# A change to a kernel

A Trainium2 kernel in raw Bass for eight cores. Each change is traced through the code before it is run; then its result is given, and at the end why.

## The inputs

From the reference program:

~~~python
kernel_name = 'mk_seq_postln_d1_jaxref_1024_2b0b7f'
~~~

The reference program's inputs, by name, type and shape, before any split over the cores:

~~~text
L0_attn_x: float32 [4, 4096, 1024]
L0_attn_W_in: float32 [1024, 3072]
L0_attn_b_in: float32 [3072]
L0_attn_k0: float32 [1, 1024, 128]
L0_attn_k1: float32 [1, 1024, 128]
L0_attn_gamma: float32 [1024]
L0_attn_beta: float32 [1024]
L0_attn_W_out: float32 [1024, 1024]
L0_attn_b_out: float32 [1024]
L0_ffn_norm1_w: float32 [1024]
L0_ffn_w1: float32 [4096, 1024]
L0_ffn_act_scale: float32 [1]
L0_ffn_act_bias: float32 [1]
L0_ffn_norm2_w: float32 [4096]
L0_ffn_w2: float32 [1024, 4096]
~~~

## The kernel

This version passes the check below. Parts that the changes do not touch are left out, as marked.

~~~python
import numpy as np
import ml_dtypes
import concourse.bass as bass
import concourse.mybir as mybir
from concourse.bass_utils import run_bass_kernel_spmd
F32 = mybir.dt.float32
BF16 = mybir.dt.bfloat16
F16 = mybir.dt.float16
F8 = mybir.dt.float8e4
OP = mybir.AluOpType
ACT = mybir.ActivationFunctionType
AX = mybir.AxisListType.X
BFnp = ml_dtypes.bfloat16
D = 1024
OPROJ = 3072
HID = 4096
KS = 128
TILE = 128
NHALO = 2
NT = 16
NALL = NHALO + NT
NWELEM = float(HID * D)
_TRIG_NAMES = ("wf1a", "wf1b", "wf2a", "wf2b", "winv1", "nwinv1", "winv2",
               "mc", "mi", "mb")
def _phase_pair(phase_int, sgn):
    P = np.mod(phase_int, 256).astype(np.int64)
    S = np.asarray(sgn, np.float64).copy()
    quarter = (P % 64 == 0)
    v0 = np.select([P == 0, P == 64, P == 128, P == 192], [0.0, 1.0, 0.0, -1.0])
    S = np.where(quarter, S * v0, S)
    P = np.where(quarter, 64, P)
    return P.astype(np.float32), S.astype(np.float32)
def _host_consts():
    N = 256
# ... lines 35 to 37 left out
    def put(name, phase, sgn):
        P, S = _phase_pair(phase, np.broadcast_to(np.asarray(sgn, np.float64),
                                                  P0.shape))
        c["P_" + name] = P
        c["SGN_" + name] = S
# ... lines 43 to 75 left out
_CONST_SPECS = (("trig_p", [128, 1280], BF16), ("trig_s", [128, 1280], BF16),
                ("ones_sq", [128, 128], F32))
_ENGS = ("tensor", "vector", "scalar", "gpsimd", "sync")
_DMA_LANES = {"DS": 12, "DQ": 12}
_SEMS = (("T", "V", "S", "Q")
         + tuple(f"DS{i}" for i in range(_DMA_LANES["DS"]))
         + tuple(f"DQ{i}" for i in range(_DMA_LANES["DQ"])))
_INC = {"tensor": "T", "vector": "V", "scalar": "S", "gpsimd": "Q"}
class Sch:
    def __init__(self):
        self.ops = {e: [] for e in _ENGS}
        self.cnt = {s: 0 for s in _SEMS}
        self.lane = {"DS": 0, "DQ": 0}
    @staticmethod
    def _flat(toks):
        out = []
        def rec(d):
            if not d:
                return
            if isinstance(d, tuple) and len(d) == 2 and isinstance(d[0], str):
                out.append(d)
                return
            for x in d:
                rec(x)
        rec(tuple(toks))
        return tuple(out)
    def op(self, eng, fn, after=(), inc=True):
        sem = _INC[eng] if inc else None
        if sem:
            self.cnt[sem] += 1
        self.ops[eng].append((fn, self._flat(after), sem, 1))
        return (sem, self.cnt[sem]) if sem else None
    def dma(self, eng, out, in_, after=(), **kw):
        q = "DQ" if eng == "gpsimd" else "DS"
        sem = f"{q}{self.lane[q]}"
        self.lane[q] = (self.lane[q] + 1) % _DMA_LANES[q]
        after = self._flat(after)
        if self.cnt[sem] > 0:
            after = after + ((sem, self.cnt[sem]),)
        self.cnt[sem] += 16
        self.ops[eng].append((lambda e: e.dma_start(out=out, in_=in_, **kw), after, sem, 16))
        return (sem, self.cnt[sem])
    def everything(self):
        return tuple((s, v) for s, v in self.cnt.items() if v > 0)
    def replay(self, eng_name, e, sems):
        waited = {}
        for fn, after, sem, by in self.ops[eng_name]:
# ... lines 123 to 136 left out
    def __init__(self, nc):
        self.nc = nc
        self.base = (nc.sbuf_base + 31) // 32 * 32
        self.total = nc.sbuf_top - self.base
        self.cur = 0
    def alloc(self, name, shape, dtype):
        per_part = int(np.prod(shape[1:])) * mybir.dt.size(dtype)
        off = (self.cur + 31) // 32 * 32
        self.cur = off + per_part
        assert self.cur <= self.total, \
            f"SBUF arena overflow at {name}: {self.cur} > {self.total}"
        return self.nc.alloc_sbuf_tensor_at(name, shape, dtype,
                                            offset=self.base + off)
def build_nc():
    nc = bass.Bass("TRN2", target_bir_lowering=False)
    dram = {}
    def din(name, shape, dtype=F32):
        dram[name] = nc.dram_tensor(name, shape, dtype, kind="ExternalInput").ap()
        return dram[name]
# ... lines 156 to 159 left out
    b_in = din("b_in", [1, OPROJ])
# ... lines 161 to 173 left out
    out_d = nc.dram_tensor("out", [NT * TILE, D], F32, kind="ExternalOutput").ap()
    sc_xp = nc.dram_tensor("sc_xp", [NT * TILE, D], BF16, kind="Internal").ap()
    ar = Arena(nc)
    A = ar.alloc
    ones_sq = A("ones_sq", [128, 128], F32)
    trig = A("trig", [128, 7 * 128], BF16)
    hm_s = A("hm_s", [128, NHALO], F32)
    cc = A("cc", [128, 4], F32)
    asab = A("asab", [128, 2], F32)
    wsum = [A(f"wsum{i}", [128, 32], F32) for i in range(2)]
    wq = [A(f"wq{i}", [128, 4], F32) for i in range(2)]
    ln = {p: A("ln" + p, [128, 5 * NALL], F32) for p in "12"}
    xp_t = [A("xp0", [128, D], BF16)]
    stat = A("stat", [128, 8 * NT], F32)
    ch = A("ch", [128, 8 * 2 * NT], F32)
    mv3 = A("mv3", [128, 5 * NT], F32)
    bnst = A("bnst", [128, 24], F32)
    ss2 = A("ss2", [128, 4 * NT], F32)
    am2 = A("am2", [128, 4 * NT], F32)
    stg = [A(f"stg{i}", [128, 1024], F32) for i in range(3)]
    stg7 = A("stg7", [128, 1024], F32)
    o_wq1 = ar.cur
    wq1 = A("wq1", [128, 8 * HID], F8)
    o_wq2 = ar.cur
    wq2a = A("wq2a", [128, 16 * D], F8)
    o_free = ar.cur
    Wg = [A(f"Wg{g}", [128, 8 * D], BF16) for g in range(3)]
    Wo = A("Wo", [128, 8 * D], BF16)
    o_K = ar.cur
    Ktab = [[A(f"K{k}{n}", [128, D], BF16) for n in "CIB"] for k in range(2)]
    o_beff = ar.cur
    beff = [A(f"beff{g}", [128, D], BF16) for g in range(3)]
    bo = A("bo", [128, D], BF16)
    o_xr = ar.cur
    xr = [A(f"xr{i}", [128, D], F32) for i in range(4)]
    o_xn = ar.cur
    xn = [A(f"xn{i}", [128, D], BF16) for i in range(2)]
    xnT = [A(f"xnT{i}", [128, D], BF16) for i in range(3)]
    o_v = ar.cur
    v_b = [A(f"v{i}", [128, D], BF16) for i in range(2)]
    x1_b = A("x1b", [128, D], BF16)
    o_x2 = ar.cur
    x2_b = A("x2b", [128, D], BF16)
    o_y1 = ar.cur
    y1 = [A(f"y1_{i}", [128, D], BF16) for i in range(2)]
    y2 = A("y2", [128, D], BF16)
    y2T = A("y2T", [128, D], BF16)
    Pb = [A(f"Pb{i}", [128, D], BF16) for i in range(4)]
    xpo = A("xpo", [128, D], BF16)
    ar.cur = o_wq1
    wst = [A(f"wst{i}", [128, D], F32) for i in range(8)]
    ar.cur = o_wq2
    stg += [A(f"stg{i}", [128, 1024], F32) for i in range(3, 7)] + [stg7]
    ar.cur = o_free + 8 * D * 2
    tg = [A(f"tg{i}", [128, 1280], BF16) for i in range(2)]
    tg += [A(f"tg{i}", [128, 1280], F32) for i in range(2, 5)]
    ar.cur = o_x2
    trigk = A("trigk", [128, 3 * 128], F32)
    gamma_s = A("gamma_s", [128, 8], F32)
    beta_s = A("beta_s", [128, 8], F32)
    assert ar.cur <= o_x2 + D * 2
    ar.cur = o_free
    wq2b = A("wq2b", [128, 16 * D], F8)
    ar.cur = o_free + 8 * D
    t1 = [A("t1_0", [128, D], F32)]
    sqj = [A("sqj0", [128, D], BF16)]
    q16 = [A("q16_0", [128, D], F16)]
    assert ar.cur == o_free + 8 * D * 2
    t1.append(A("t1_1", [128, D], F32))
    sqj.append(A("sqj1", [128, D], BF16))
    q16 += [A(f"q16_{i}", [128, D], F16) for i in (1, 2)]
    xp_t += [A(f"xp{i}", [128, D], BF16) for i in (1, 2)]
    xq2o = [A("xq2o0", [128, D], BF16)]
    assert ar.cur == o_free + 16 * D * 2
    nw2r = A("nw2r", [128, HID], BF16)
    xq2o.append(A("xq2o1", [128, D], BF16))
    xq1T1 = A("xq1T1", [128, D], BF16)
    assert ar.cur <= o_free + 24 * D * 2
    ar.cur = o_K
    t2f = {2: A("t2f2", [128, D], F32)}
    ar.cur = o_K + 3 * D * 2
    t2f[3] = A("t2f3", [128, D], F32)
    ar.cur = o_beff
    t2f[0], t2f[1] = (A(f"t2f{i}", [128, D], F32) for i in range(2))
    ar.cur = o_xr + 2 * D * 4
    r1s = [A(f"r1s{i}", [128, D], F32) for i in range(2)]
    ar.cur = o_xn
    xq1 = A("xq1", [128, D], BF16)
    xq1T = [A("xq1T0", [128, D], BF16), xq1T1]
    nw1r = A("nw1r", [128, D], BF16)
    ar.cur = o_v
    xq2T = [A(f"xq2T{i}", [128, D], BF16) for i in range(4)]
    assert ar.cur == o_y1
    out_t = A("outb", [128, D], F32)
    sch = Sch()
    op, dma = sch.op, sch.dma
    from contextlib import ExitStack
    ctx = ExitStack()
    ps = [ctx.enter_context(nc.psum_tensor(f"ps{i}", [128, 1024], F32)) for i in range(4)]
    sems = {s: ctx.enter_context(nc.semaphore("sem_" + s)) for s in _SEMS}
    free = {}
    F = free.get
    turn = [0, 1, 2, 3]
    def rot():
        i = turn.pop(0)
        turn.append(i)
        return i, F(f"ps{i}")
    def half(i, h):
        return ps[i][:, h * 512:(h + 1) * 512]
    def act(out, in_, func, after=(), **kw):
        return op("scalar", lambda e: e.activation(out, in_, func, **kw), after)
    def tt(out, a, b, o, after=()):
        return op("vector", lambda e: e.tensor_tensor(out, a, b, o), after)
    def ts(out, a, s1, s2, o0, o1=None, after=()):
        if o1 is None:
            return op("vector", lambda e: e.tensor_scalar(out, a, s1, None, o0), after)
        return op("vector", lambda e: e.tensor_scalar(out, a, s1, s2, o0, o1), after)
    def stt(out, a, s, b, o0, o1, after=()):
        return op("vector", lambda e: e.scalar_tensor_tensor(out, a, s, b, o0, o1), after)
    def table(sid, after=()):
        op("scalar", lambda e: e.add_instruction(mybir.InstLoadActFuncSet(
            name=nc.get_next_instruction_name(), act_func_set_id=sid, ins=[], outs=[])),
           after, inc=False)
    from concourse.hw_specs import get_activation_tables
    sin_set = log_set = None
    for _i, _funcs in enumerate(get_activation_tables(nc.m.arch).values()):
        fs = set(_funcs)
        if sin_set is None and ACT.Sin in fs:
            sin_set = _i
        if log_set is None and {ACT.Identity, ACT.Square, ACT.Relu, ACT.Abs, ACT.Sign,
                                ACT.Ln, ACT.Exp}.issubset(fs):
            log_set = _i
    MAGIC = 12582912.0
    tok_c = None
    for i, val in enumerate((1e-5, 1e-8, -MAGIC)):
        tok_c = op("vector", (lambda i, val: lambda e: e.memset(cc[:, i:i + 1], val))(i, val))
    eps5, eps8, nmagic = (cc[:, i:i + 1] for i in range(3))
    def xsrc(j):
        return x_halo[j * TILE:(j + 1) * TILE, :] if j < NHALO else \
            x_own[(j - NHALO) * TILE:(j - NHALO + 1) * TILE, :]
    tok_x, tok_ln1, tok_xn, tok_xnT, tok_xadd = {}, {}, {}, {}, {}
    tok_v, tok_x1, tok_x2, tok_y1, tok_y2, tok_y2T = {}, {}, {}, {}, {}, {}
    tok_r, tok_ln2, tok_st, out_ps = {}, {}, {}, {}
    def xload(j):
        tok_x[j] = dma("sync", xr[j % 4][:], xsrc(j), (F(f"xr{j % 4}"),))
    tok_tp = dma("sync", tg[0][:], dram["c_trig_p"])
    tok_ts = dma("sync", tg[1][:], dram["c_trig_s"])
    tok_bt = dma("sync", beta_s[:], beta_t)
    tok_gm = dma("sync", gamma_s[:], gamma_t)
    tok_kT = [dma("sync", stg[3 + k_][:], kT_d[k_]) for k_ in range(2)]
    xload(0)
    xload(1)
    tok_ones = dma("sync", ones_sq[:], dram["c_ones_sq"])
    acc = stg[5:8]
    tok_bin = []
    for g in range(3):
        z = op("vector", (lambda g: lambda e: e.memset(acc[g][:], 0.0))(g))
        tok_bin.append(dma("sync", acc[g][0:1, :], b_in[:, g * D:(g + 1) * D], (z,)))
    tok_hm = dma("sync", hm_s[:], hm)
    tok_wst = [None] * 24
    def wst_load(p, after=()):
        g, c = divmod(p, 8)
        tok_wst[p] = dma("gpsimd", wst[p % 8][:],
                         W_in[c * 128:(c + 1) * 128, g * D:(g + 1) * D], after)
    for p in range(8):
# ... lines 339 to 345 left out
    def trig_sin():
        tP, tA, tB, tC = (tg[i][:] for i in (0, 2, 3, 4))
        k = ts(tA, tP, _chi, None, OP.mult, after=(tok_tp,))
        k = stt(tB, tP, _clo, tA, OP.mult, OP.add, (k,))
        k = ts(tA, tP, 128.5, None, OP.is_gt, after=(k,))
        k = stt(tC, tA, -_thi, tB, OP.mult, OP.add, (k,))
        k = stt(tB, tA, -_tlo, tC, OP.mult, OP.add, (k,))
        tok_trig["s"] = act(tC, tB, ACT.Sin, (k,))
        table(log_set)
    def trig_signs():
        k = tok_trig["s"]
        tok_trig["k"] = tt(trigk[:], tg[4][:, 896:1280], tg[1][:, 896:1280], OP.mult, (k, tok_ts))
        tok_trig["f"] = tt(trig[:], tg[4][:, 0:896], tg[1][:, 0:896], OP.mult)
        free["tg"] = tok_trig["f"]
    wf = {n: trig[:, i * 128:(i + 1) * 128] for i, n in enumerate(_TRIG_NAMES[:7])}
    km = [trigk[:, i * 128:(i + 1) * 128] for i in range(3)]
    def rsqrt(tmp, dst, src, n, eps, after):
        a = act(tmp, src, ACT.Ln, (after, tok_c), scale=1.0 / n, bias=eps)
        return act(dst, tmp, ACT.Exp, (a,), scale=-0.5)
    def ln_stats(pre, j, buf, sink, after):
        nmu, sq, lv, rs, nmr = (ln[pre][:, 5 * j + i:5 * j + i + 1] for i in range(5))
        a = act(sink[:], buf[:], ACT.Identity, after, scale=-1.0 / D, accum_out=nmu)
        b = act(sink[:], buf[:], ACT.Square, (a,), bias=nmu, accum_out=sq)
        b = rsqrt(lv, rs, sq, D, eps5, b)
        return act(nmr, nmu, ACT.Identity, (b,), scale=rs)
    def ln_norm(pre, j, buf, dst, tok):
        rs, nmr = ln[pre][:, 5 * j + 3:5 * j + 4], ln[pre][:, 5 * j + 4:5 * j + 5]
        return act(dst[:], buf[:], ACT.Identity, (tok,), scale=rs, bias=nmr)
    def ln1(j):
        t = ln_stats("1", j, xr[j % 4], xn[j % 2], (tok_x[j], F(f"xn{j % 2}")))
        tok_xn[j] = ln_norm("1", j, xr[j % 4], xn[j % 2], t)
        if j < NHALO:
            free[f"xr{j % 4}"] = tok_xn[j]
        tok_xnT[j] = dma("sync", xnT[j % 3][:].rearrange("p (j r) -> p j r", j=8), xn[j % 2][:],
                         (tok_xn[j], F(f"xnT{j % 3}")), transpose=True)
        free[f"xn{j % 2}"] = tok_xnT[j]
    tok_wg = [None] * 3
    tok_beff = [None] * 3
    tok_cast, tok_acc = [None] * 24, [None] * 24
    def refill(p):
        if p + 8 < 24 and tok_cast[p] and tok_acc[p]:
            wst_load(p + 8, (tok_cast[p], tok_acc[p]))
    def cast(p):
        g, c = divmod(p, 8)
        tok_cast[p] = tok_wg[g] = act(
            Wg[g][:, c * D:(c + 1) * D], wst[p % 8][:], ACT.Identity,
            (tok_wst[p], tok_gm, F("tg") if g else None), scale=gamma_s[:, c:c + 1])
        refill(p)
    def beta_sum(p):
        g, c = divmod(p, 8)
        w = wst[p % 8]
        tok_acc[p] = stt(acc[g][:], w[:], beta_s[:, c:c + 1], acc[g][:], OP.mult, OP.add,
                         (tok_wst[p], tok_acc[p - 1] if c else (tok_bt, tok_bin[g])))
        refill(p)
    def bias(g):
        i, fr = rot()
        mm = None
        for h in range(2):
            mm = op("tensor", (lambda h: lambda e: e.matmul(
                half(i, h), ones_sq[:], acc[g][:, h * 512:(h + 1) * 512], start=True,
                stop=True))(h), (fr, tok_acc[8 * g + 7], tok_ones), inc=(h == 1))
        tok_beff[g] = act(beff[g][:], ps[i][:], ACT.Identity, (mm,))
        free[f"ps{i}"] = tok_beff[g]
        free[f"stg{5 + g}"] = mm
        if g == 2:
            free["wst"] = (tok_cast[23], tok_acc[23])
            free["x2"] = (tok_K[0], tok_K[1], tok_cast[23], tok_acc[23])
    tok_K = [None, None]
    def filter_part(k_, n):
        i, fr = rot()
        mm = None
        for h in range(2):
            mm = op("tensor", (lambda h: lambda e: e.matmul(
                half(i, h), km[n], stg[3 + k_][:, h * 512:(h + 1) * 512],
                start=True, stop=True))(h), (fr, tok_trig["k"], tok_kT[k_]), inc=(h == 1))
        tok_K[k_] = op("vector", lambda e: e.tensor_copy(Ktab[k_][n][:], ps[i][:]), (mm,))
        free[f"ps{i}"] = tok_K[k_]
        free[f"stg{3 + k_}"] = mm
    def project(j, g):
        i, fr = rot()
        mm = None
        for h in range(2):
            for c in range(8):
                mm = op("tensor", (lambda h, c: lambda e: e.matmul(
                    half(i, h), xnT[j % 3][:, c * 128:(c + 1) * 128],
                    Wg[g][:, c * D + h * 512:c * D + (h + 1) * 512],
                    start=(c == 0), stop=(c == 7)))(h, c),
                    (tok_xnT[j], tok_wg[g], fr) if h == 0 and c == 0 else (),
                    inc=(h == 1 and c == 7))
        if g == (2 if j >= 2 else j):
            free[f"xnT{j % 3}"] = mm
        return i, mm
    v_ps = {}
    def proj_v(j, out=True):
        v_ps[j] = project(j, 0)
        if j == NALL - 1:
            free["Wg0"] = free["sqj0"] = free["t1_0"] = free["q16_0"] = v_ps[j][1]
        if out:
            proj_v_out(j)
    def proj_v_out(j):
        i, mm = v_ps[j]
        dst = v_b[j % 2]
        t = tt(dst[:], ps[i][:], beff[0][:], OP.add, (mm, tok_beff[0], F(f"v{j % 2}")))
        free[f"ps{i}"] = t
        if j < NHALO:
            t = ts(dst[:], dst[:], hm_s[:, j:j + 1], None, OP.mult, after=(t, tok_hm))
        tok_v[j] = t
    def proj_gate(j, g):
        i, mm = project(j, g)
        dst = (x1_b, x2_b)[g - 1]
        t = tt(dst[:], ps[i][:], beff[g][:], OP.add, (mm, tok_beff[g], F(f"x{g}")))
        free[f"ps{i}"] = t
        (tok_x1, tok_x2)[g - 1][j] = t
        if j == NALL - 1:
            seam(g, mm, t)
    def conv_fwd(k_, prev, cur, tp, tc):
        banks = []
        for a, b in (("wf1a", "wf1b"), ("wf2a", "wf2b")):
            i, fr = rot()
            mm = None
            for h in range(2):
                s = slice(h * 512, (h + 1) * 512)
                op("tensor", (lambda a, i, h, s: lambda e: e.matmul(
                    half(i, h), wf[a], prev[:, s], start=True, stop=False))(a, i, h, s),
                    (fr, tp, tok_trig["f"]), inc=False)
                mm = op("tensor", (lambda b, i, h, s: lambda e: e.matmul(
                    half(i, h), wf[b], cur[:, s], start=False, stop=True))(b, i, h, s),
                    (tc,), inc=(h == 1))
            banks.append((i, mm))
        return banks
    def conv_prod(k_, banks):
        toks = []
        for n, (re, tab) in enumerate(((0, 0), (0, 1), (1, 1), (1, 2))):
            i, mm = banks[re]
            toks.append(tt(Pb[n][:], ps[i][:], Ktab[k_][tab][:], OP.mult,
                           (mm, tok_K[k_], F(f"Pb{n}"))))
            free[f"ps{i}"] = toks[-1]
        free[f"K{k_}"] = toks[-1]
        return toks
    def conv_inv(toks):
        i, fr = rot()
        mm = None
        for n, w in enumerate(("winv1", "winv2", "nwinv1", "winv2")):
            for h in range(2):
                s = slice(h * 512, (h + 1) * 512)
                mm = op("tensor", (lambda n, w, h, s: lambda e: e.matmul(
                    half(i, h), wf[w], Pb[n][:, s], start=(n == 0), stop=(n == 3),
                    skip_group_check=True))(n, w, h, s),
                    (fr, toks[n]), inc=(n == 3 and h == 1))
        for n in range(4):
            free[f"Pb{n}"] = mm
        return i, mm
    def gate1(j, i, mm):
        tok_y1[j] = tt(y1[j % 2][:], ps[i][:], x1_b[:], OP.mult,
                       (mm, tok_x1[j], F(f"y1_{j % 2}")))
        free[f"ps{i}"] = tok_y1[j]
        free["x1"] = tok_y1[j]
    def gate2(j, i, mm):
        tok_y2[j] = tt(y2[:], ps[i][:], x2_b[:], OP.mult, (mm, tok_x2[j], F("y2")))
        free[f"ps{i}"] = tok_y2[j]
        free["x2"] = tok_y2[j]
        tok_y2T[j] = dma("sync", y2T[:].rearrange("p (j r) -> p j r", j=8), y2[:],
                         (tok_y2[j], F("y2T")), transpose=True)
        free["y2"] = tok_y2T[j]
    def project_out(j):
        i, fr = rot()
        mm = None
        for h in range(2):
            for c in range(8):
                mm = op("tensor", (lambda h, c: lambda e: e.matmul(
                    half(i, h), y2T[:, c * 128:(c + 1) * 128],
                    Wo[:, c * D + h * 512:c * D + (h + 1) * 512],
                    start=(c == 0), stop=(c == 7)))(h, c),
                    (tok_y2T[j], tok_wo, fr) if h == 0 and c == 0 else (),
                    inc=(h == 1 and c == 7))
        free["y2T"] = mm
        out_ps[j] = (i, mm)
    def residual(j):
        i, mm = out_ps[j]
        b = xr[j % 4]
        tok_r[j] = stt(b[:], b[:], 2.0, ps[i][:], OP.mult, OP.add, (mm, tok_xadd[j]))
        free[f"ps{i}"] = tok_r[j]
    def w_piece(w, n):
        if w == 0:
            c, dc = divmod(n, 8)
            return (w1_t[dc * 128:(dc + 1) * 128, c * 1024:(c + 1) * 1024],
                    wq1[:, dc * HID + c * 1024:dc * HID + (c + 1) * 1024])
        return (w2_t[n * 128:(n + 1) * 128, :],
                (wq2a, wq2b)[n // 16][:, (n % 16) * D:(n % 16 + 1) * D])
    jobs = [("sum", 0, n) for n in range(32)] + [("sum", 1, n) for n in range(8)]
    for n in range(24):
        jobs += [("round", 0, n), ("sum", 1, 8 + n)]
    jobs += [("round", 0, n) for n in range(24, 32)]
    jobs += [("round", 1, n) for n in range(32)]
    jbuf = [k % 8 for k in range(96)]
    for n in range(32):
        may = [0, 1, 2, 7] + [b for b in (4, 5, 6) if n < 4 * (b - 3)]
        jbuf.append(min(may, key=lambda b: max([-1] + [k for k, x in enumerate(jbuf) if x == b])))
    jnext = [None] * 128
    first = []
    seen = {}
    for k_, b_ in enumerate(jbuf):
        if b_ in seen:
            jnext[seen[b_]] = k_
        else:
            first.append(k_)
        seen[b_] = k_
    jload = [None] * 128
    tok_wsum = [[None] * 32, [None] * 32]
    tok_wqd = {}
    tok_scale = [None, None]
    njob = [0]
    def job_load(k_):
        kind, w, n = jobs[k_]
        b = jbuf[k_]
        jload[k_] = dma("gpsimd", stg[b][:], w_piece(w, n)[0], (F(f"stg{b}"),))
    tok_u = {}
    def whole(k_):
        kind, w, n = jobs[k_]
        if kind == "round" and k_ not in tok_u:
            assert tok_scale[w]
            b = stg[jbuf[k_]]
            tok_u[k_] = op("gpsimd", lambda e: e.tensor_scalar(
                b[:], b[:], wq[w][:, 1:2], MAGIC, OP.mult, OP.add), (jload[k_], tok_scale[w]))
    def work(count):
        for k_ in range(njob[0], min(128, njob[0] + count)):
            kind, w, n = jobs[k_]
            b = stg[jbuf[k_]]
            whole(k_)
            if k_ + 1 < 128:
                whole(k_ + 1)
            if kind == "sum":
                t = act(b[:], b[:], ACT.Abs, (jload[k_],), accum_out=wsum[w][:, n:n + 1])
                tok_wsum[w][n] = t
            else:
                dst = w_piece(w, n)[1]
                over = free["wst"] if w == 0 else F(f"stg{3 + n // 4}") if n < 16 else \
                    free["Wg0"] if n < 24 else free["q1_0"]
                t = act(dst, b[:], ACT.Sign, (tok_u[k_], tok_c, over), bias=nmagic,
                        saturate=False)
                tok_wqd[w, n] = t
            free[f"stg{jbuf[k_]}"] = t
            if jnext[k_] is not None:
                job_load(jnext[k_])
        njob[0] = min(128, njob[0] + count)
    def mean_a(w):
        free[f"tot{w}"] = op("vector", lambda e: e.reduce_sum(
            wq[w][:, 0:1], wsum[w][:], axis=AX), tuple(tok_wsum[w]))
    def mean_b(w):
        i, fr = rot()
        mm = op("tensor", lambda e: e.matmul(ps[i][:, 0:1], ones_sq[:], wq[w][:, 0:1],
                                             start=True, stop=True), (fr, free[f"tot{w}"]))
        t = ts(wq[w][:, 2:3], ps[i][:, 0:1], 1.0 / NWELEM, 1e-5, OP.mult, OP.max, (mm,))
        free[f"ps{i}"] = t
        tok_scale[w] = op("vector", lambda e: e.reciprocal(wq[w][:, 1:2], wq[w][:, 2:3]), (t,))
    def wdone(w):
        return tuple(tok_wqd[w, n] for n in range(32))
    def col(buf, n, t, i):
        return buf[:, n * t + i:n * t + i + 1]
    def round_to(dst, src, m_col, toks, h=None):
        if h is None:
            h = 1 + n16[0] % 2
            n16[0] += 1
        a = ts(q16[h][:], src, m_col, 1536.0, OP.mult, OP.add, (toks, F(f"q16_{h}")))
        free[f"q16_{h}"] = b = ts(dst[0][:], q16[h][:], -1536.0, None, OP.add,
                                  after=(a, F(dst[1])))
        return a, b
    def scales(t, pre, amax, w, rs_tok, amax_tok):
        lv, rs, c, ic, m, kk = (col(ch, 8, 2 * t + pre, i) for i in range(6))
        cts = ts(c, amax, rs, 1e-5, OP.mult, OP.max, (rs_tok, amax_tok))
        a = op("vector", lambda e: e.reciprocal(ic, c), (cts,))
        tm = ts(m, ic, rs, 127.0, OP.mult, OP.mult, (a,))
        tk = ts(kk, c, wq[w][:, 2:3], 1.0 / 127.0, OP.mult, OP.mult)
        return {"m": m, "tm": tm, "k": kk, "tk": tk}
# ... lines 620 to 622 left out
    def xp_load(t):
        U[t] = {"ld": dma("sync", xp_t[t % 3][:], sc_xp[t * TILE:(t + 1) * TILE, :],
                          (F(f"xp{t % 3}"), tok_st[t + NHALO]))}
    def quant1_act(t):
        d = U[t]
        k = min(t, 1)
        ss = col(stat, 8, t, 0)
        d["sq"] = free[f"sqj{k}"] = act(sqj[k][:], xp_t[t % 3][:], ACT.Square,
                                        (d["ld"], F(f"sqj{k}")), accum_out=ss)
        d["rs"] = rsqrt(col(ch, 8, 2 * t, 0), col(ch, 8, 2 * t, 1), ss, D, eps8, d["sq"])
    def quant1_dve(t):
        d = U[t]
        k = min(t, 1)
        am = col(stat, 8, t, 1)
        b = tt(t1[k][:], xp_t[t % 3][:], nw1r[:], OP.mult, (d["ld"], tok_nw1[0], F(f"t1_{k}")))
        c = op("vector", lambda e: e.reduce_max(am, t1[k][:], axis=AX,
                                                apply_absolute_value=True), (b,))
        d.update(scales(t, 0, am, 0, d["rs"], c))
        free[f"t1_{k}"], q = round_to((xq1, "xq1"), t1[k][:], d["m"], (d["tm"], b),
                                      0 if t == 0 else None)
        if t == 0:
            free["q1_0"] = (d["sq"], q)
        d["xT"] = dma("sync", xq1T[t % 2][:].rearrange("p (j r) -> p j r", j=8), xq1[:],
                      (q, F(f"xq1T{t % 2}")), transpose=True)
        free["xq1"] = d["xT"]
    def quant1(t):
        quant1_act(t)
        quant1_dve(t)
    def up_mm(t, c, i):
        d = U[t]
        mm = None
        for h in range(2):
            for dc in range(8):
                o = dc * HID + c * 1024 + h * 512
                mm = op("tensor", (lambda dc, h, o: lambda e: e.matmul(
                    half(i, h), xq1T[t % 2][:, dc * 128:(dc + 1) * 128], wq1[:, o:o + 512],
                    start=(dc == 0), stop=(dc == 7)))(dc, h, o),
                    (d["xT"], F(f"ps{i}"), wdone(0) if t == 0 and c == 0 else None)
                    if h == 0 and dc == 0 else (), inc=(h == 1 and dc == 7))
        if c == 3:
            free[f"xq1T{t % 2}"] = mm
        d[c] = (i, mm)
    def up_act(t, c):
        d = U[t]
        i, mm = d[c]
        r = r1s[c % 2]
        free[f"ps{i}"] = a = act(r[:], ps[i][:], ACT.Relu, (mm, d["tk"], F(f"r1s{c % 2}")),
                                 scale=d["k"])
        a = act(r[:], r[:], ACT.Square, (a,))
        a = act(t2f[c][:], r[:], ACT.Identity, (a, tok_as, tok_ab, F(f"t2f{c}")),
                scale=asab[:, 0:1], bias=asab[:, 1:2])
        a = act(sqj[1][:], t2f[c][:], ACT.Square, (a, F("sqj1")), accum_out=col(ss2, 4, t, c))
        free["sqj1"] = a
        d["a", c] = a
    def up_dve(t, c):
        a = U[t]["a", c]
        b = tt(t2f[c][:], t2f[c][:], nw2r[:, c * 1024:(c + 1) * 1024], OP.mult, (a, tok_nw2[0]))
        m = op("vector", lambda e: e.reduce_max(col(am2, 4, t, c), t2f[c][:], axis=AX,
                                                apply_absolute_value=True), (b,))
        e_ = Dn.setdefault(t, {"ss": [], "t": [], "am": [], "xT": []})
        e_["ss"].append(a)
        e_["t"].append(b)
        e_["am"].append(m)
    def up(t, c, i):
        up_mm(t, c, i)
        up_act(t, c)
        up_dve(t, c)
    def quant2(t):
        d = Dn[t]
        ss, am = col(stat, 8, t, 2), col(stat, 8, t, 3)
        a = op("vector", lambda e: e.reduce_sum(ss, ss2[:, 4 * t:4 * t + 4], axis=AX),
               tuple(d["ss"]))
        b = op("vector", lambda e: e.reduce_max(am, am2[:, 4 * t:4 * t + 4], axis=AX),
               tuple(d["am"]))
        a = rsqrt(col(ch, 8, 2 * t + 1, 0), col(ch, 8, 2 * t + 1, 1), ss, HID, eps8, a)
        d.update(scales(t, 1, am, 1, a, b))
    def round2(t, c):
        d = Dn[t]
        o = xq2o[c % 2]
        free[f"t2f{c}"], q = round_to((o, f"xq2o{c % 2}"), t2f[c][:], d["m"], (d["tm"], d["t"][c]))
        x = dma("sync", xq2T[c][:].rearrange("p (j r) -> p j r", j=8), o[:],
                (q, F(f"xq2T{c}")), transpose=True)
        free[f"xq2o{c % 2}"] = x
        d["xT"].append(x)
    def down(t, c):
        i = 2 + t % 2
        d = Dn[t]
        mm = None
        for h in range(2):
            for q in range(8):
                n = c * 8 + q
                o = (n % 16) * D + h * 512
                mm = op("tensor", (lambda q, n, h, o: lambda e: e.matmul(
# ... lines 716 to 718 left out
                    (d["xT"][c], F(f"ps{i}") if c == 0 else None, wdone(1) if t == 0 else None)
                    if h == 0 and q == 0 else (), inc=(h == 1 and q == 7))
        free[f"xq2T{c}"] = mm
        d["mm"] = mm
    def add_stats(t):
        d = Dn[t]
        i = 2 + t % 2
        a = stt(out_t[:], ps[i][:], d["k"], xp_t[t % 3][:], OP.mult, OP.add,
                (d["mm"], d["tk"], F("outb")))
        free[f"ps{i}"] = a
        free[f"xp{t % 3}"] = a
        bs = bnst[:, 12 * (t % 2):12 * (t % 2) + 12]
        for h in range(2):
            b = op("vector", (lambda h: lambda e: e.bn_stats(
                bs[:, h * 6:(h + 1) * 6], out_t[:, h * 512:(h + 1) * 512]))(h), (a,))
        b = op("vector", lambda e: e.bn_aggr(mv3[:, 5 * t:5 * t + 2], bs), (b,))
        d["mv"] = ts(mv3[:, 5 * t:5 * t + 1], mv3[:, 5 * t:5 * t + 1], -1.0, None, OP.mult,
                     after=(b,))
    def norm(t):
        nmu, var, lv, rs, nmr = (col(mv3, 5, t, i) for i in range(5))
        a = rsqrt(lv, rs, var, 1, eps5, Dn[t]["mv"])
        a = act(nmr, nmu, ACT.Identity, (a,), scale=rs)
        a = act(out_t[:], out_t[:], ACT.Identity, (a,), bias=nmr, scale=rs)
        free["outb"] = dma("sync", out_d[t * TILE:(t + 1) * TILE, :], out_t[:], (a,))
    def seam(g, mm, t):
        for b in (("t1_1", "sqj1", "q16_1", "q16_2", "xp1", "xp2", "xq2o0") if g == 1 else
                  ("xq2o1", "xq1T1")):
            free[b] = mm
        if g == 2:
            tok_nw2.append(dma("gpsimd", nw2r[:], nw2_r[0, :].partition_broadcast(128), (mm,)))
            free["t2f0"] = free["t2f1"] = (t, tok_xadd[NALL - 1])
    def ln2(j):
        t = ln_stats("2", j, xr[j % 4], xpo, (tok_r[j], F("xpo")))
        t = ln_norm("2", j, xr[j % 4], xpo, t)
        free[f"xr{j % 4}"] = t
        if j + 4 < NALL:
            xload(j + 4)
        tok_st[j] = dma("sync", sc_xp[(j - NHALO) * TILE:(j - NHALO + 1) * TILE, :], xpo[:], (t,))
        free["xpo"] = tok_st[j]
    def first_fwd(i):
        f1 = conv_fwd(0, v_b[(i - 1) % 2], v_b[i % 2], tok_v[i - 1], tok_v[i])
        free[f"v{(i + 1) % 2}"] = free["v"] = f1[1][1]
        return conv_prod(0, f1)
    def first_inv(i, p1):
        gate1(i, *conv_inv(p1))
    def bias_out(j):
        tok_xadd[j] = op("gpsimd", lambda e: e.tensor_tensor(
            xr[j % 4][:], xr[j % 4][:], bo[:], OP.add), (tok_xn[j], tok_boh))
    def step(i, w_a=0, w_b=0, mean=None):
        c2 = NHALO <= i - 1 < NALL
        c1 = i < NALL
        if c2:
            f2 = conv_fwd(1, y1[(i - 2) % 2], y1[(i - 1) % 2], tok_y1[i - 2], tok_y1[i - 1])
            free[f"y1_{i % 2}"] = f2[1][1]
        if i < NALL and NHALO <= i - 2:
            residual(i - 2)
        if mean is not None:
            mean_a(mean)
        if c2:
            p2 = conv_prod(1, f2)
        if i >= NALL and i - 2 < NALL:
            if i == NALL:
                up_dve(0, 0)
            residual(i - 2)
        if c1:
            proj_gate(i, 1)
        if i == NALL - 2:
            xp_load(0)
            tok_nw1.append(dma("gpsimd", nw1r[:], nw1_r[0, :].partition_broadcast(128),
                               (F("xnT0"),)))
        if i == NALL - 1:
            xp_load(1)
        if mean is not None:
            mean_b(mean)
        if i == NALL:
            up_mm(0, 1, rot()[0])
        if c2:
            gate2(i - 1, *conv_inv(p2))
        if i == NALL:
            quant1_dve(1)
            free["r1s1"] = F("xr3")
            free["t2f3"] = F("K1")
            up_act(0, 1)
            up_dve(0, 1)
            up_mm(0, 2, rot()[0])
            up_mm(0, 3, rot()[0])
        if NHALO <= i - 2 < NALL:
            ln2(i - 2)
        elif i == 3:
            xload(5)
        if i == NALL - 1:
            quant1_act(1)
        work(w_a)
        if i + 2 < NALL:
            ln1(i + 2)
        if c1:
            proj_gate(i, 2)
            p1 = first_fwd(i)
        if i + 1 < NALL:
            proj_v(i + 1)
        elif i == NALL - 1:
            free["r1s0"] = F("xr2")
            free["t2f2"] = F("K0")
            up_mm(0, 0, rot()[0])
            up_act(0, 0)
        if i == NALL - 2:
            quant1_act(0)
        work(w_b)
        if c1:
            first_inv(i, p1)
        if i + 1 < NALL:
            bias_out(i + 1)
        if i == NALL - 2:
            quant1_dve(0)
        elif i == NALL:
            up_act(0, 2)
            up_act(0, 3)
            up_dve(0, 2)
            up_dve(0, 3)
        if c2:
            project_out(i - 1)
    tok_nw1 = []
    def both(*ps_):
        for p in ps_:
            cast(p)
            beta_sum(p)
    table(sin_set)
# ... lines 846 to 849 left out
    beta_sum(1)
    trig_signs()
    filter_part(0, 0)
    both(2)
    filter_part(0, 1)
    ln1(0)
    both(3)
    filter_part(0, 2)
    both(4)
    filter_part(1, 0)
    ln1(1)
    both(5)
    filter_part(1, 1)
    both(6)
    filter_part(1, 2)
    both(7)
    xload(2)
    xload(3)
    proj_v(0, False)
    proj_v(1, False)
    bias(0)
    both(8, 9)
    proj_v_out(0)
    proj_v_out(1)
    both(10)
    ln1(2)
    both(11, 12)
    p1 = first_fwd(1)
    xload(4)
    both(13, 14)
    proj_v(2)
    both(15)
    ln1(3)
    bias(1)
    proj_gate(1, 1)
    both(16, 17)
    first_inv(1, p1)
    proj_gate(2, 1)
    both(18, 19)
    p1 = first_fwd(2)
    both(20, 21)
    proj_v(3)
    both(22, 23)
    ln1(4)
    first_inv(2, p1)
    for k_ in first[:4]:
        job_load(k_)
    tok_bo = dma("gpsimd", bo[:], b_out[0, :].partition_broadcast(128))
    tok_as = dma("sync", asab[:, 0:1], as_i[0, :].partition_broadcast(128))
    tok_ab = dma("sync", asab[:, 1:2], ab_i[0, :].partition_broadcast(128))
    tok_wo = tuple(dma("gpsimd", Wo[:, c * D:(c + 1) * D], W_out[c * 128:(c + 1) * 128, :])
                   for c in range(8))
    bias(2)
    proj_gate(2, 2)
    work(4)
    tok_boh = ts(bo[:], bo[:], 0.5, None, OP.mult, after=(tok_bo,))
    bias_out(2)
    bias_out(3)
    for k_ in first[4:]:
        job_load(k_)
    done_sum = [False, False]
    for i in range(3, NALL + 2):
        mean = None
        for w, last in ((0, 31), (1, 87)):
            if njob[0] > last and not done_sum[w]:
                mean, done_sum[w] = w, True
        if i <= 15:
            step(i, *((6, 2) if mean is None else (3, 5)), mean)
        elif i == 16:
            step(i, 4, 6, mean)
        elif i == 17:
            step(i, 3, 4, mean)
        elif i == 18:
            step(i, 3, 0, mean)
        else:
            step(i, 0, 0, mean)
    assert njob[0] == 128 and all(done_sum)
    for c in range(2):
        free[f"xq2T{c}"] = free["v"]
    free["xq2T2"], free["xq2T3"] = free["x1"], free["x2"]
    free["outb"] = (F("y1_0"), F("y1_1"))
    for s in range(1, NT + 2):
# ... lines 932 to 937 left out
            add_stats(o)
        if t + 1 < NT:
            xp_load(t + 1)
        if t < NT:
            up(t, 0, 0)
            up(t, 1, 1)
        if 0 <= o < NT:
            norm(o)
        if 0 <= p < NT:
            down(p, 0)
            round2(p, 3)
        if t + 1 < NT:
            quant1(t + 1)
# ... lines 951 to 960 left out
    with nc.Block() as block:
        @block.sync
        def _(e):
            sch.replay("sync", e, sems)
            for s, v in final:
                e.wait_ge(sems[s], v)
        @block.tensor
        def _(e):
            sch.replay("tensor", e, sems)
        @block.vector
        def _(e):
            sch.replay("vector", e, sems)
        @block.scalar
        def _(e):
            sch.replay("scalar", e, sems)
        @block.gpsimd
        def _(e):
            sch.replay("gpsimd", e, sems)
    ctx.close()
    return nc
def kernel(L0_attn_x, L0_attn_W_in, L0_attn_b_in, L0_attn_k0, L0_attn_k1,
# ... lines 982 to 985 left out
    B, T, _ = x.shape
# ... lines 987 to 1032 left out
~~~

## The check

Each version is built for the chip and then run in the instruction-level simulator with its race detector on. The run must end, and the outputs must be finite and agree with the reference within bounds. A version can fail by a data race, a semaphore race, a deadlock, NaN or inf, wrong values, a read of memory that it has not written, or a refusal by the build. The simulator fills memory that was never written with NaN and refuses most reads of bytes that still belong to an earlier tile.

## Change 1, to the kernel above

~~~diff
--- before.py
+++ after.py
@@ -191,7 +191,6 @@
     ss2 = A("ss2", [128, 4 * NT], F32)
     am2 = A("am2", [128, 4 * NT], F32)
     stg = [A(f"stg{i}", [128, 1024], F32) for i in range(3)]
-    stg7 = A("stg7", [128, 1024], F32)
     o_wq1 = ar.cur
     wq1 = A("wq1", [128, 8 * HID], F8)
     o_wq2 = ar.cur
@@ -205,7 +204,7 @@
     beff = [A(f"beff{g}", [128, D], BF16) for g in range(3)]
     bo = A("bo", [128, D], BF16)
     o_xr = ar.cur
-    xr = [A(f"xr{i}", [128, D], F32) for i in range(4)]
+    xr = [A(f"xr{i}", [128, D], F32) for i in range(5)]
     o_xn = ar.cur
     xn = [A(f"xn{i}", [128, D], BF16) for i in range(2)]
     xnT = [A(f"xnT{i}", [128, D], BF16) for i in range(3)]
@@ -223,7 +222,7 @@
     ar.cur = o_wq1
     wst = [A(f"wst{i}", [128, D], F32) for i in range(8)]
     ar.cur = o_wq2
-    stg += [A(f"stg{i}", [128, 1024], F32) for i in range(3, 7)] + [stg7]
+    stg += [A(f"stg{i}", [128, 1024], F32) for i in range(3, 7)]
     ar.cur = o_free + 8 * D * 2
     tg = [A(f"tg{i}", [128, 1280], BF16) for i in range(2)]
     tg += [A(f"tg{i}", [128, 1280], F32) for i in range(2, 5)]
@@ -255,8 +254,12 @@
     t2f[3] = A("t2f3", [128, D], F32)
     ar.cur = o_beff
     t2f[0], t2f[1] = (A(f"t2f{i}", [128, D], F32) for i in range(2))
-    ar.cur = o_xr + 2 * D * 4
-    r1s = [A(f"r1s{i}", [128, D], F32) for i in range(2)]
+    r1s = []
+    for i, k in enumerate((4, 0)):
+        ar.cur = o_xr + k * D * 4
+        r1s.append(A(f"r1s{i}", [128, D], F32))
+    ar.cur = o_xr + 3 * D * 4
+    stg.append(A("stg7", [128, 1024], F32))
     ar.cur = o_xn
     xq1 = A("xq1", [128, D], BF16)
     xq1T = [A("xq1T0", [128, D], BF16), xq1T1]
@@ -315,20 +318,20 @@
     tok_v, tok_x1, tok_x2, tok_y1, tok_y2, tok_y2T = {}, {}, {}, {}, {}, {}
     tok_r, tok_ln2, tok_st, out_ps = {}, {}, {}, {}
     def xload(j):
-        tok_x[j] = dma("sync", xr[j % 4][:], xsrc(j), (F(f"xr{j % 4}"),))
-    tok_tp = dma("sync", tg[0][:], dram["c_trig_p"])
-    tok_ts = dma("sync", tg[1][:], dram["c_trig_s"])
+        tok_x[j] = dma("sync", xr[j % 5][:], xsrc(j), (F(f"xr{j % 5}"),))
     tok_bt = dma("sync", beta_s[:], beta_t)
     tok_gm = dma("sync", gamma_s[:], gamma_t)
+    tok_tp = dma("sync", tg[0][:], dram["c_trig_p"])
+    acc = (stg[0], stg[5], stg[6])
+    tok_bin = []
+    for g in range(3):
+        z = op("vector", (lambda g: lambda e: e.memset(acc[g][:], 0.0))(g))
+        tok_bin.append(dma("sync", acc[g][0:1, :], b_in[:, g * D:(g + 1) * D], (z,)))
+    tok_ts = dma("sync", tg[1][:], dram["c_trig_s"])
     tok_kT = [dma("sync", stg[3 + k_][:], kT_d[k_]) for k_ in range(2)]
     xload(0)
     xload(1)
     tok_ones = dma("sync", ones_sq[:], dram["c_ones_sq"])
-    acc = stg[5:8]
-    tok_bin = []
-    for g in range(3):
-        z = op("vector", (lambda g: lambda e: e.memset(acc[g][:], 0.0))(g))
-        tok_bin.append(dma("sync", acc[g][0:1, :], b_in[:, g * D:(g + 1) * D], (z,)))
     tok_hm = dma("sync", hm_s[:], hm)
     tok_wst = [None] * 24
     def wst_load(p, after=()):
@@ -362,21 +365,25 @@
     def rsqrt(tmp, dst, src, n, eps, after):
         a = act(tmp, src, ACT.Ln, (after, tok_c), scale=1.0 / n, bias=eps)
         return act(dst, tmp, ACT.Exp, (a,), scale=-0.5)
-    def ln_stats(pre, j, buf, sink, after):
+    def ln_parts(pre, j, buf, dst, sink, after):
         nmu, sq, lv, rs, nmr = (ln[pre][:, 5 * j + i:5 * j + i + 1] for i in range(5))
         a = act(sink[:], buf[:], ACT.Identity, after, scale=-1.0 / D, accum_out=nmu)
+        yield
         b = act(sink[:], buf[:], ACT.Square, (a,), bias=nmu, accum_out=sq)
+        yield
         b = rsqrt(lv, rs, sq, D, eps5, b)
-        return act(nmr, nmu, ACT.Identity, (b,), scale=rs)
-    def ln_norm(pre, j, buf, dst, tok):
-        rs, nmr = ln[pre][:, 5 * j + 3:5 * j + 4], ln[pre][:, 5 * j + 4:5 * j + 5]
-        return act(dst[:], buf[:], ACT.Identity, (tok,), scale=rs, bias=nmr)
-    def ln1(j):
-        t = ln_stats("1", j, xr[j % 4], xn[j % 2], (tok_x[j], F(f"xn{j % 2}")))
-        tok_xn[j] = ln_norm("1", j, xr[j % 4], xn[j % 2], t)
+        b = act(nmr, nmu, ACT.Identity, (b,), scale=rs)
+        yield act(dst[:], buf[:], ACT.Identity, (b,), scale=rs, bias=nmr)
+    def ln1(j, between=(0, 0)):
+        x, n, T = xr[j % 5], xn[j % 2], xnT[j % 3]
+        parts = ln_parts("1", j, x, n, n, (tok_x[j], F(f"xn{j % 2}")))
+        for k in between:
+            next(parts)
+            work(k)
+        tok_xn[j] = next(parts)
         if j < NHALO:
-            free[f"xr{j % 4}"] = tok_xn[j]
-        tok_xnT[j] = dma("sync", xnT[j % 3][:].rearrange("p (j r) -> p j r", j=8), xn[j % 2][:],
+            free[f"xr{j % 5}"] = tok_xn[j]
+        tok_xnT[j] = dma("sync", T[:].rearrange("p (j r) -> p j r", j=8), n[:],
                          (tok_xn[j], F(f"xnT{j % 3}")), transpose=True)
         free[f"xn{j % 2}"] = tok_xnT[j]
     tok_wg = [None] * 3
@@ -406,7 +413,7 @@
                 stop=True))(h), (fr, tok_acc[8 * g + 7], tok_ones), inc=(h == 1))
         tok_beff[g] = act(beff[g][:], ps[i][:], ACT.Identity, (mm,))
         free[f"ps{i}"] = tok_beff[g]
-        free[f"stg{5 + g}"] = mm
+        free[f"stg{(0, 5, 6)[g]}"] = mm
         if g == 2:
             free["wst"] = (tok_cast[23], tok_acc[23])
             free["x2"] = (tok_K[0], tok_K[1], tok_cast[23], tok_acc[23])
@@ -418,7 +425,7 @@
             mm = op("tensor", (lambda h: lambda e: e.matmul(
                 half(i, h), km[n], stg[3 + k_][:, h * 512:(h + 1) * 512],
                 start=True, stop=True))(h), (fr, tok_trig["k"], tok_kT[k_]), inc=(h == 1))
-        tok_K[k_] = op("vector", lambda e: e.tensor_copy(Ktab[k_][n][:], ps[i][:]), (mm,))
+        tok_K[k_] = act(Ktab[k_][n][:], ps[i][:], ACT.Identity, (mm,))
         free[f"ps{i}"] = tok_K[k_]
         free[f"stg{3 + k_}"] = mm
     def project(j, g):
@@ -522,7 +529,7 @@
         out_ps[j] = (i, mm)
     def residual(j):
         i, mm = out_ps[j]
-        b = xr[j % 4]
+        b = xr[j % 5]
         tok_r[j] = stt(b[:], b[:], 2.0, ps[i][:], OP.mult, OP.add, (mm, tok_xadd[j]))
         free[f"ps{i}"] = tok_r[j]
     def w_piece(w, n):
@@ -537,9 +544,10 @@
         jobs += [("round", 0, n), ("sum", 1, 8 + n)]
     jobs += [("round", 0, n) for n in range(24, 32)]
     jobs += [("round", 1, n) for n in range(32)]
-    jbuf = [k % 8 for k in range(96)]
+    ring = (1, 2, 3, 4, 0, 5, 6)
+    jbuf = [ring[k % 7] for k in range(96)]
     for n in range(32):
-        may = [0, 1, 2, 7] + [b for b in (4, 5, 6) if n < 4 * (b - 3)]
+        may = [0, 1, 2] + ([7] if n >= 17 else []) + [b for b in (4, 5, 6) if n < 4 * (b - 3)]
         jbuf.append(min(may, key=lambda b: max([-1] + [k for k, x in enumerate(jbuf) if x == b])))
     jnext = [None] * 128
     first = []
@@ -563,7 +571,7 @@
     def whole(k_):
         kind, w, n = jobs[k_]
         if kind == "round" and k_ not in tok_u:
-            assert tok_scale[w]
+            assert tok_scale[w] and jload[k_]
             b = stg[jbuf[k_]]
             tok_u[k_] = op("gpsimd", lambda e: e.tensor_scalar(
                 b[:], b[:], wq[w][:, 1:2], MAGIC, OP.mult, OP.add), (jload[k_], tok_scale[w]))
@@ -747,12 +755,15 @@
         if g == 2:
             tok_nw2.append(dma("gpsimd", nw2r[:], nw2_r[0, :].partition_broadcast(128), (mm,)))
             free["t2f0"] = free["t2f1"] = (t, tok_xadd[NALL - 1])
-    def ln2(j):
-        t = ln_stats("2", j, xr[j % 4], xpo, (tok_r[j], F("xpo")))
-        t = ln_norm("2", j, xr[j % 4], xpo, t)
-        free[f"xr{j % 4}"] = t
-        if j + 4 < NALL:
-            xload(j + 4)
+    def ln2(j, between=(0, 0)):
+        b = xr[j % 5]
+        parts = ln_parts("2", j, b, xpo, xpo, (tok_r[j], F("xpo")))
+        for k in between:
+            next(parts)
+            work(k)
+        free[f"xr{j % 5}"] = t = next(parts)
+        if j + 5 < NALL:
+            xload(j + 5)
         tok_st[j] = dma("sync", sc_xp[(j - NHALO) * TILE:(j - NHALO + 1) * TILE, :], xpo[:], (t,))
         free["xpo"] = tok_st[j]
     def first_fwd(i):
@@ -763,80 +774,81 @@
         gate1(i, *conv_inv(p1))
     def bias_out(j):
         tok_xadd[j] = op("gpsimd", lambda e: e.tensor_tensor(
-            xr[j % 4][:], xr[j % 4][:], bo[:], OP.add), (tok_xn[j], tok_boh))
-    def step(i, w_a=0, w_b=0, mean=None):
-        c2 = NHALO <= i - 1 < NALL
-        c1 = i < NALL
-        if c2:
-            f2 = conv_fwd(1, y1[(i - 2) % 2], y1[(i - 1) % 2], tok_y1[i - 2], tok_y1[i - 1])
-            free[f"y1_{i % 2}"] = f2[1][1]
-        if i < NALL and NHALO <= i - 2:
+            xr[j % 5][:], xr[j % 5][:], bo[:], OP.add), (tok_xn[j], tok_boh))
+    def step(i, mean=None):
+        f2 = conv_fwd(1, y1[(i - 2) % 2], y1[(i - 1) % 2], tok_y1[i - 2], tok_y1[i - 1])
+        free[f"y1_{i % 2}"] = f2[1][1]
+        if NHALO <= i - 2:
             residual(i - 2)
         if mean is not None:
             mean_a(mean)
-        if c2:
-            p2 = conv_prod(1, f2)
-        if i >= NALL and i - 2 < NALL:
-            if i == NALL:
-                up_dve(0, 0)
-            residual(i - 2)
-        if c1:
-            proj_gate(i, 1)
+        p2 = conv_prod(1, f2)
+        proj_gate(i, 1)
+        if mean is not None:
+            mean_b(mean)
         if i == NALL - 2:
             xp_load(0)
             tok_nw1.append(dma("gpsimd", nw1r[:], nw1_r[0, :].partition_broadcast(128),
                                (F("xnT0"),)))
+            free["stg7"] = F("xr3")
         if i == NALL - 1:
             xp_load(1)
-        if mean is not None:
-            mean_b(mean)
-        if i == NALL:
-            up_mm(0, 1, rot()[0])
-        if c2:
-            gate2(i - 1, *conv_inv(p2))
-        if i == NALL:
-            quant1_dve(1)
-            free["r1s1"] = F("xr3")
-            free["t2f3"] = F("K1")
-            up_act(0, 1)
-            up_dve(0, 1)
-            up_mm(0, 2, rot()[0])
-            up_mm(0, 3, rot()[0])
-        if NHALO <= i - 2 < NALL:
-            ln2(i - 2)
-        elif i == 3:
-            xload(5)
-        if i == NALL - 1:
-            quant1_act(1)
-        work(w_a)
+        gate2(i - 1, *conv_inv(p2))
+        if NHALO <= i - 2:
+            ln2(i - 2, (1, 1))
+        else:
+            work(2)
+        work(2)
         if i + 2 < NALL:
-            ln1(i + 2)
-        if c1:
-            proj_gate(i, 2)
-            p1 = first_fwd(i)
+            ln1(i + 2, (1, 1))
+        proj_gate(i, 2)
+        p1 = first_fwd(i)
         if i + 1 < NALL:
             proj_v(i + 1)
-        elif i == NALL - 1:
-            free["r1s0"] = F("xr2")
+            if i == NALL - 2:
+                quant1_act(0)
+                for k_ in first_late:
+                    job_load(k_)
+                work(6)
+            else:
+                work(2)
+        else:
+            free["r1s0"] = F("xr4")
+            free["r1s1"] = F("xr0")
             free["t2f2"] = F("K0")
             up_mm(0, 0, rot()[0])
+            quant1_act(1)
             up_act(0, 0)
-        if i == NALL - 2:
-            quant1_act(0)
-        work(w_b)
-        if c1:
-            first_inv(i, p1)
+            work(3)
+        first_inv(i, p1)
         if i + 1 < NALL:
             bias_out(i + 1)
         if i == NALL - 2:
             quant1_dve(0)
-        elif i == NALL:
-            up_act(0, 2)
-            up_act(0, 3)
-            up_dve(0, 2)
-            up_dve(0, 3)
-        if c2:
-            project_out(i - 1)
+        project_out(i - 1)
+    def last_step():
+        i = NALL
+        f2 = conv_fwd(1, y1[(i - 2) % 2], y1[(i - 1) % 2], tok_y1[i - 2], tok_y1[i - 1])
+        free[f"y1_{i % 2}"] = f2[1][1]
+        residual(i - 2)
+        p2 = conv_prod(1, f2)
+        free["t2f3"] = F("K1")
+        up_mm(0, 1, rot()[0])
+        up_act(0, 1)
+        gate2(i - 1, *conv_inv(p2))
+        quant1_dve(1)
+        up_dve(0, 0)
+        ln2(i - 2)
+        up_mm(0, 2, rot()[0])
+        up_act(0, 2)
+        up_dve(0, 1)
+        up_mm(0, 3, rot()[0])
+        up_act(0, 3)
+        project_out(i - 1)
+        work(3)
+        residual(i - 1)
+        up_dve(0, 2)
+        up_dve(0, 3)
     tok_nw1 = []
     def both(*ps_):
         for p in ps_:
@@ -853,45 +865,47 @@
     both(2)
     filter_part(0, 1)
     ln1(0)
+    xload(2)
     both(3)
     filter_part(0, 2)
     both(4)
     filter_part(1, 0)
     ln1(1)
+    xload(3)
     both(5)
     filter_part(1, 1)
     both(6)
     filter_part(1, 2)
     both(7)
-    xload(2)
-    xload(3)
     proj_v(0, False)
     proj_v(1, False)
     bias(0)
-    both(8, 9)
+    both(8)
     proj_v_out(0)
     proj_v_out(1)
-    both(10)
+    both(9)
     ln1(2)
-    both(11, 12)
+    xload(4)
+    both(10, 11)
     p1 = first_fwd(1)
-    xload(4)
-    both(13, 14)
+    both(12, 13)
     proj_v(2)
-    both(15)
     ln1(3)
+    xload(5)
+    xload(6)
+    both(14, 15)
     bias(1)
     proj_gate(1, 1)
     both(16, 17)
     first_inv(1, p1)
     proj_gate(2, 1)
     both(18, 19)
+    ln1(4)
     p1 = first_fwd(2)
     both(20, 21)
     proj_v(3)
+    first_inv(2, p1)
     both(22, 23)
-    ln1(4)
-    first_inv(2, p1)
     for k_ in first[:4]:
         job_load(k_)
     tok_bo = dma("gpsimd", bo[:], b_out[0, :].partition_broadcast(128))
@@ -905,24 +919,17 @@
     tok_boh = ts(bo[:], bo[:], 0.5, None, OP.mult, after=(tok_bo,))
     bias_out(2)
     bias_out(3)
-    for k_ in first[4:]:
+    first_late = [k_ for k_ in first if jbuf[k_] == 7]
+    for k_ in [k_ for k_ in first[4:] if k_ not in first_late]:
         job_load(k_)
     done_sum = [False, False]
-    for i in range(3, NALL + 2):
+    for i in range(3, NALL):
         mean = None
         for w, last in ((0, 31), (1, 87)):
             if njob[0] > last and not done_sum[w]:
                 mean, done_sum[w] = w, True
-        if i <= 15:
-            step(i, *((6, 2) if mean is None else (3, 5)), mean)
-        elif i == 16:
-            step(i, 4, 6, mean)
-        elif i == 17:
-            step(i, 3, 4, mean)
-        elif i == 18:
-            step(i, 3, 0, mean)
-        else:
-            step(i, 0, 0, mean)
+        step(i, mean)
+    last_step()
     assert njob[0] == 128 and all(done_sum)
     for c in range(2):
         free[f"xq2T{c}"] = free["v"]
@@ -941,6 +948,8 @@
         if t < NT:
             up(t, 0, 0)
             up(t, 1, 1)
+        if s == 1:
+            ln2(NALL - 1)
         if 0 <= o < NT:
             norm(o)
         if 0 <= p < NT:
~~~

### Trace

1. Hunks in order.
 - The separate `stg7` goes; `xr` grows to five slots.
 - `stg7` is allocated at `o_xr + 3*D*4`, `r1s0` at slot 4, `r1s1` at slot 0.
 - `acc` becomes stg 0, 5, 6; early sync loads are reordered.
 - `ln_stats`/`ln_norm` become the generator `ln_parts`, with `work` between its parts.
 - The K-table copy moves to ScalarE.
 - `jbuf` uses a ring of seven, with buffer 7 only for n>=17.
 - `step` is rewritten, `last_step` added, `ln2(17)` moved to s==1, and the preamble order changed.

2. Space. 4096 B leave with the old `stg7` and 4096 B arrive with `xr4`. `stg3..6` still fill the 16384 B of `wq2a`. The cursor is reset to `o_xn` after the new overlays, and `assert ar.cur == o_y1` still compares equal values. The peak is unchanged. `stg.append` makes it index 7.

3. Can the new order deadlock? Each token comes from an op already appended, and each engine replays its own list in append order, so append order is itself a legal schedule. The danger is therefore a token read from `free` or a dict too early, which can mean a race, a KeyError, an assert or a read of memory that it has not written. The rest hunts for that.

4. xr with five slots. `xload(2..4)` hit fresh slots. `xload(5)` waits `xr0` = `tok_xn[0]`, set by `ln1(0)`; `xload(6)` waits `tok_xn[1]`. Halo tiles get no `bias_out`, so ScalarE is their last reader. After that `ln2(j)` loads j+5: step 4 loads 7, used by `ln1(7)` in step 5. A middle trip: step 10 runs `ln2(8)`, loads 13 into slot 3, and `ln1(13)` comes in step 11. The last is `ln2(12)` in step 14 loading 17, with `ln1(17)` in step 15. Every load precedes its reader.

5. xnT and v in the preamble. `ln1(3)` needs xnT0, freed by `project(0,0)`. `ln1(4)` needs xnT1, freed by `proj_gate(1,1)`, which still stands before it. `ln1(5)` in step 3 needs xnT2 from `proj_gate(2,2)`, also earlier. `proj_v(2)` follows `first_fwd(1)` (frees v0) and `proj_v(3)` follows `first_fwd(2)` (frees v1). `proj_gate(2,1)` follows `first_inv(1)`, which frees x1. `bias(1)` follows piece 15 and `bias(2)` piece 23.

6. acc. Group 0 accumulates in stg0 and groups 1 and 2 in stg5, stg6; `free[f"stg{(0, 5, 6)[g]}"]` names the same three. `first[:4]` loads stg 1,2,3,4: two fresh, two freed by `filter_part`. stg 0,5,6 load after `bias(2)`. The memsets feed the bias-row DMAs through `(z,)`.

7. K tables on ScalarE. The source is PSUM fp32 and the output bf16 SBUF, a legal direction. Identity is in `log_set`, whose load precedes these ops. `conv_prod` waits `tok_K[k_]`, now an S count, and `free["x2"]` also carries it, covering `trigk`: each copy waits for the matmul that read it. Is only the last of three tokens enough? ScalarE is strict FIFO by the Trainium skill's TensorE page, and the last S count includes the earlier increments.

8. Job counts. Preamble 4. Step 3: 2+2+2+2 = 8; steps 4 to 15: 2+2+2+2 = 8 each. After step 15: 4+104 = 108. Step 16: 2+2+6 = 10, giving 118; step 17: 2+2+3 = 7, giving 125; `last_step` 3, giving 128. The final assert holds.

9. Means. After step 6 njob is 36, over 31, so mean 0 runs in step 7 before jobs 36..43; `whole(40)` finds `tok_scale[0]`. After step 13 njob is 92, over 87, so mean 1 runs in step 14 before jobs 92..99; `whole(96)` finds `tok_scale[1]`.

10. jbuf tail. Last ring uses: 5 at 89, 6 at 90, 1 at 91, 2 at 92, 3 at 93, 4 at 94, 0 at 95. Jobs 96 on take 5,6,1,2 | 0,5,6,1 | 2,0,6,1 | 2,0,1,2 | 0, then 7 at 113, 1, 2, 0, 7 and so on to 127. Does a round-1 write land on a live stg? n=0..3 overwrite stg3 (last 93), n=4..7 stg4 (94), n=8..11 stg5 (last job 101), n=12..15 stg6 (last 106). Each is finished and is named by `over`.

11. Late buffer 7. `first_late` is [113]. In step 16 the jobs before its load are 108..111, and `whole` reaches 112 only. Then job 113 is loaded and `work(6)` runs 112..117, so `assert ... jload[k_]` holds. Is xr3 dead? Its tiles are 3, 8, 13; `ln2(13)` ran in step 15, and `free["stg7"] = F("xr3")` in step 16 takes that token. No xload(18) exists. Residual and bias writes to slot 3 are upstream of that ScalarE token.

12. Other late destinations. n=16..23 are jobs 112..119 and need `free["Wg0"]`, set by `proj_v(17)` just before `work(6)`. n>=24 starts at job 120 in step 17 and needs `q1_0`, set by `quant1_dve(0)` at the end of step 16. `up_mm(0,0)` needs all round-0 jobs (below 96); njob is then 122.

13. r1s. `r1s0` over xr4: last tile 14, `ln2(14)` in step 16. `r1s1` over xr0: last tile 15, `ln2(15)` earlier in step 17. Tiles 16 and 17 live in slots 1 and 2, untouched by r1s or stg7, so delaying `ln2(17)` to s==1 is safe for its input. t2f0/1 wait `tok_xadd[17]` via `seam(2)`; t2f2 waits K0 after `first_fwd(17)`; t2f3 waits K1 after `conv_prod(1)`.

14. PSUM rotation at the end. Let `up_mm(0,0)` take bank pair a, `first_inv` a+1, `project_out(16)` a+2. In `last_step`, conv_fwd takes a+3 and a (freed by `up_act(0,0)`), `up_mm(0,1)` a+1 (freed by gate1), conv_inv a+2 (freed by `residual(16)`), `up_mm(0,2)` a+3 and `up_mm(0,3)` a (both freed by conv_prod), `project_out(17)` a+1 (freed by `up_act(0,1)`). `residual(17)` frees it before the fixed-bank loop. In ordinary steps the project_out pair is released by residual after two rotations, before reuse; the extra mean_b rotation lands on the released pair.

15. Generators. Three `next` calls: sums, squares, then the yielded final token. Interleaved `work` uses other buffers, and the parts chain on `(a,)` and `(b,)`. `tok_st[17]` is set at s==1, while `xp_load(15)` comes much later. `up_dve(0,c)` appends in order 0..3, so `d["t"][c]` matches. xpo has no overlay. The bodies of `replay` and `down` are partly unseen and unchanged.

16. Forecast: no fault found. The riskiest new access is the load of job 113 into stg7 over xr3; it is closed by `free["stg7"] = F("xr3")` standing before `job_load` of `first_late` in step 16. A pass is expected.

Verdict before the run: it passes the check (chance of passing: 90 in 100).

### Result

The version passed the check. It also gave the right result on a Trainium2 chip.

## Why change 1 passed

A near version read memory that it had not written, or went out of bounds:

~~~text
RuntimeError: Attempt to read data for sbuf tensor stg7_143 (id: 106) accessed memory that's potentially conflicting with
  - xr3_83 (line 148, 
~~~

From that version to this one:

~~~diff
--- before.py
+++ after.py
@@ -548,5 +548,5 @@
     jbuf = [ring[k % 7] for k in range(96)]
     for n in range(32):
-        may = [0, 1, 2] + ([7] if n >= 16 else []) + [b for b in (4, 5, 6) if n < 4 * (b - 3)]
+        may = [0, 1, 2] + ([7] if n >= 17 else []) + [b for b in (4, 5, 6) if n < 4 * (b - 3)]
         jbuf.append(min(may, key=lambda b: max([-1] + [k for k, x in enumerate(jbuf) if x == b])))
     jnext = [None] * 128
@@ -572,5 +572,5 @@
         kind, w, n = jobs[k_]
         if kind == "round" and k_ not in tok_u:
-            assert tok_scale[w]
+            assert tok_scale[w] and jload[k_]
             b = stg[jbuf[k_]]
             tok_u[k_] = op("gpsimd", lambda e: e.tensor_scalar(
~~~

The tight place is the look-ahead in `work`: for each job it also calls `whole(k_ + 1)`, which appends the Pool `tensor_scalar` of the next job if that is a round job. Buffer 7 now lies over slot 3 of `xr`, so its first job is loaded late, in the step for `NALL - 2`, just before `work(6)`.

When that step begins 108 jobs are done, and its three `work` calls before the load cover jobs 108 to 111. The last of them calls `whole(112)`. With `n >= 17`, job 112 (n=16) takes buffer 0, already loaded. Job 113 is the first on buffer 7, and its op is appended only inside `work(6)`, after `job_load`.

With `n >= 16`, job 112 itself takes buffer 7. `whole(112)` then runs with `jload[112]` still None. `_flat` drops None, so the Pool op carries no load wait, and it reads `stg7` while the bytes are still `xr3`. This is the read that the message reports; it names both tensors, and that the reader is this Pool op is inferred from the code. The added `assert tok_scale[w] and jload[k_]` would turn such an early call into a build error. That tile 13 has left slot 3 by the load is declared by `free["stg7"] = F("xr3")`; the waits of Pool's earlier loads for jobs 111, 112, 114 and 115, on later ScalarE counts, already give it. The rule comes from the code and the message.

The trace in hindsight. Step 11 decided it: "`whole` reaches 112 only", with 113 the first job on buffer 7. Steps 8 and 10 supply its numbers, and both recount: 4+13*8 = 108, then 118, 125, 128; jobs 108 to 112 on buffers 2, 0, 1, 2, 0, then 7.



Step 16 named `free["stg7"] = F("xr3")` as the closing line. It names the token for the load, which Pool's earlier waits on later ScalarE counts already cover; the near version broke on the one-job margin that step 11 had counted. Step 7's claim about the table load rests partly on the left-out call of `trig_sin`. Step 15 leaves `replay` and `down` partly unseen; the passing run gives no sign of a fault there.

To carry over. When a buffer's first load is postponed in a kernel that issues work one job ahead, count the job that the look-ahead touches just before the load, and check that its token is not None, since a dropped None removes the wait silently.
